# A change to a kernel

A Trainium2 kernel in raw Bass. Each change is traced through the code before it is run; then its result is given, and at the end why.

## The inputs

The reference program's inputs, by name, type and shape:

~~~text
x: float32 [4, 256, 128]
ctx_1024: float32 [4, 256, 128]
mask_1x1xSxS2_ik0: int32 [1, 1, 256, 256]
mask_BxS2_bk0: bool [4, 256]
L0_xattn_w_q: float32 [128, 128]
L0_xattn_b_q: float32 [128]
L0_xattn_w_k: float32 [128, 128]
L0_xattn_b_k: float32 [128]
L0_xattn_w_v: float32 [128, 128]
L0_xattn_b_v: float32 [128]
L0_xattn_w_o: float32 [128, 128]
L0_xattn_b_o: float32 [128]
L0_ffn_classifier_weight: float32 [40, 128]
L0_ffn_e_score_correction_bias: float32 [40]
L0_ffn_gate_up_proj: float32 [40, 128, 128]
L0_ffn_down_proj: float32 [32, 128, 64]
L1_xattn_Wq: float32 [128, 128]
L1_xattn_bq: float32 [128]
L1_xattn_Wk: float32 [128, 128]
L1_xattn_bk: float32 [128]
L1_xattn_Wo: float32 [128, 128]
L1_xattn_bo: float32 [128]
L1_ffn_scale: float32 [128]
L1_ffn_centroids: float32 [8, 128]
L1_ffn_up_w: float32 [8, 128, 512]
L1_ffn_down_w: float32 [8, 256, 128]
~~~

## The kernel

This version passes the check below. Parts that the changes do not touch are left out, as marked.

~~~python
import math
from contextlib import ExitStack
import numpy as np
import concourse.bass as bass
from concourse import mybir
F32 = mybir.dt.float32
F32R = mybir.dt.float32r
BF16 = mybir.dt.bfloat16
I32 = mybir.dt.int32
U8 = mybir.dt.uint8
ALU = mybir.AluOpType
ACT = mybir.ActivationFunctionType
AX = mybir.AxisListType
P = 128
B, S, D = 4, 256, 128
T = B * S
TILES = T // P
QT = S // P
H0, DK = 16, 8
PAIRS = H0 // 2
# ... lines 21 to 25 left out
UNITS = 16
CHUNK = UNITS * P
GROUPS, GT = 2, 512
# ... lines 29 to 37 left out
DOWN_LAG = 3
N_DENSE = GROUPS * UNITS
LOW_ON_DVE = N_DENSE - 1
HID = CHUNK // E1
BLOCKS = GT // P + E1 - 1
ROW = 264
# ... lines 44 to 48 left out
for _name, _n in (("bq", 1), ("bqr", 1), ("bk", 1), ("bkr", 1), ("wq", D), ("wqr", D), ("wk", D), ("wkr", D),
                  ("wv", D), ("wo", D), ("wq1", D), ("wk1", D), ("wo1", D), ("cls", E_ALL), ("cent", E1),
                  ("bq1", 1), ("bk1", 1), ("scale", 1)):
# ... lines 52 to 57 left out
def misc_uses():
    uses = []
    for s in range(SLOTS):
        uses += [t for t in slot_tasks(s) if t[0] in MISC_READER]
    for n in range(2 * N_DENSE):
# ... lines 63 to 87 stand in the diff
        return [("kproj", 0), ("xT", 0), ("qproj", 0), ("kproj", 1), ("xT", 1), ("qproj", 1), ("vproj", 0)]
    if s == PAIRS - 1:
        tasks.append(("vproj", 1))
    for b in range(B):
        for name, at in PREP.items():
            if b > 1 and s == PAIRS * (b - 2) + at:
# ... lines 94 to 98 left out
def tail_tasks(s, b):
    return [(name, b) for name, at in TAIL.items() if s == PAIRS * b + B_START + PAIRS + 1 + at]
def unit_tasks(n, late):
# ... lines 102 to 110 stand in the diff
    uses = misc_uses()
    k = uses.index(task)
    return sum(1 for t in uses[:k + 1] if MISC_READER[t[0]] == MISC_READER[task[0]])
def build(nc, x, ctx_t, ctx_tok, mask_q, mask_k, pad, small, rows, experts, ident, rope, sel, sort, fill, out):
    with ExitStack() as ctx:
        def sb(name, shape, dt=F32):
            return ctx.enter_context(nc.sbuf_tensor(name, shape, dt))
        def sem(name):
            return ctx.enter_context(nc.semaphore(name))
        psum = ctx.enter_context(nc.psum_tensor("psum", [P, 8, 512], F32))
        row_blocks = [nc.dram_tensor(f"row_blocks{g}", [BLOCKS * P, ROW], F32, kind="Internal").ap() for g in range(GROUPS)]
# ... lines 122 to 136 left out
        ropet = sb("ropet", [P, 4, S])
# ... lines 138 to 143 left out
        late = sb("late", [P, 4096])
# ... lines 145 to 148 left out
        xnT = sb("xnT", [P, 2, S])
        early = sb("early", [P, 6144])
# ... lines 151 to 180 left out
        cls32 = xnT
        wT = sb("wT", [P, T], BF16)
        ws0 = sb("ws0", [P, 3, 2, CHUNK], F32R)
        we = big[:, :].rearrange("p (h n) -> p h n", h=2)
        xs = sb("xs", [P, 2, T], F32R)
# ... lines 186 to 195 stand in the diff
        pT1 = [[halves[1][:, a, :].rearrange("p (k q) -> p k q", k=QT) for a in range(2)],
               [ctxn[:, :, :, :].rearrange("p a t d -> p (a t d)").rearrange("p (k q) -> p k q", k=QT), ctxnT[:, :, :]]]
        nm1 = sb("nm1", [P, 2, QT])
        sum1 = sb("sum1", [P, 2, QT])
        row_tok = late[:, 0:4 * ROW].rearrange("p (t c) -> p t c", c=ROW)
        sortc = sb("sortc", [P, SORT_COLS])
        row_blk = [t.rearrange("p (j c) -> p j c", c=ROW) for t in (
            early[:, 2560:2560 + BLOCKS * ROW],
            late[:, 4 * ROW:4 * ROW + BLOCKS * ROW])]
# ... lines 205 to 207 left out
        place_i = sb("place_i", [P, GROUPS, 4], I32)
        token_i = sb("token_i", [P, GROUPS, BLOCKS], I32)
        weight_i = sb("weight_i", [P, GROUPS, BLOCKS], I32)
# ... lines 211 to 223 left out
        so_le = so[:, 160:160 + BLOCKS * E1].rearrange("p (j e) -> p j e", e=E1)
        so_n, so_first, so_end = so[:, 248:256], so[:, 256:264], so[:, 264:272]
        so_expert = so[:, 276:276 + BLOCKS]
        in_x, in_x1, in_xrest, in_ctx0, in_ctx, in_qkw, in_small, in_ident, in_rope, in_ropek, in_mask, in_rows, in_pad, in_late = (
            sem(n) for n in ("in_x", "in_x1", "in_xrest", "in_ctx0", "in_ctx", "in_qkw", "in_small", "in_ident", "in_rope", "in_ropek",
                             "in_mask", "in_rows", "in_pad", "in_late"))
        ones_rows = sem("ones_rows")
        in_raw = [sem(f"in_raw{i}") for i in range(12)]
        scratch_k = [sem(f"scratch_k{b}") for b in range(B)]
        scratch_q = [sem(f"scratch_q{b}") for b in range(B)]
# ... lines 234 to 240 stand in the diff
            sem(n) for n in ("blk_u", "blk_h", "blk_y", "blk_xhi", "blk_silu", "blk_hid", "blk_hhi", "blk_hlo", "blk_out"))
        dve_self, pool_self, act_self = sem("dve_self"), sem("pool_self"), sem("act_self")
        misc_full, misc_dve, misc_act = sem("misc_full"), sem("misc_dve"), sem("misc_act")
        consts_ready, masks_ready, norm_stats, normed = (sem(n) for n in ("consts_ready", "masks_ready", "norm_stats", "normed"))
        maxes_read = sem("maxes_read")
        hidden_ready, up_read, nm1_ready, dve_consts, qk_ready, routed, x4_ready = (
            sem(n) for n in ("hidden_ready", "up_read", "nm1_ready", "dve_consts", "qk_ready",
                             "routed", "x4_ready"))
        last_lo_ready, csum_done = sem("last_lo_ready"), sem("csum_done")
        rw_ready, skip_normed, rms_ready, shift_ready = (
            sem(n) for n in ("rw_ready", "skip_normed", "rms_ready", "shift_ready"))
        rstd_ready, qks_ready, pool_consts, wsplit, lo_ready, acc4_ready = (
            sem(n) for n in ("rstd_ready", "qks_ready", "pool_consts", "wsplit", "lo_ready", "acc4_ready"))
        exps_done, pv_evicted, act_exp_rt, silu_ready, hi_ready, y_evicted, whi_ready, xsq_done, qhi_ready = (
            sem(n) for n in ("exps_done", "pv_evicted", "act_exp_rt", "silu_ready", "hi_ready", "y_evicted",
                             "whi_ready", "xsq_done", "qhi_ready"))
        notfull_done, scores_max, scores_exp, pv_done, gates_done, wb_done, y_done = (
            sem(n) for n in ("notfull_done", "scores_max", "scores_exp", "pv_done", "gates_done", "wb_done", "y_done"))
# ... lines 259 to 264 left out
        def small_w(name):
            return sm[:, SM[name][0]:SM[name][1]]
# ... lines 267 to 291 left out
        def _(sp):
# ... lines 293 to 296 left out
            sp.dma_start(id32[:, :], ident).then_inc(in_ident, 16)
            sp.dma_start(sm[:, 0:SMALL_QK], small[:, 0:SMALL_QK]).then_inc(in_qkw, 16)
            sp.dma_start(ctxT[:, 0:S], ctx_t[:, 0:S]).then_inc(in_ctx0, 16)
            sp.dma_start(ropet[:, 2:4, :], rope[:, 2:4, :]).then_inc(in_ropek, 16)
            sp.dma_start(maskq_i[:, 0, :, :], mask_q).then_inc(in_mask, 16)
            sp.dma_start(maskq_i[:, 1, :, :], mask_k).then_inc(in_mask, 16)
            sp.dma_start(ropet[:, 0:2, :], rope[:, 0:2, :]).then_inc(in_rope, 16)
            x_batches(1, 2, in_x1)
            sp.dma_start(ctxT[:, S:T], ctx_t[:, S:T]).then_inc(in_ctx, 16)
            sp.dma_start(sm[:, SMALL_QK:SMALL], small[:, SMALL_QK:SMALL]).then_inc(in_small, 16)
            sp.dma_start(rowb[:, :], rows.to_broadcast([P, ROWS])).then_inc(in_rows, 16)
            def late_loads():
                x_batches(2, B, in_xrest)
                sp.dma_start(sg[:, :, :], sel[:, 0:1024]).then_inc(in_late, 16)
                sp.dma_start(h32[:, :, :], sel[:, 1024:2048]).then_inc(in_late, 16)
                sp.dma_start(pad8, pad.to_broadcast([P, T])).then_inc(in_pad, 16)
                sp.dma_start(ctxk[:, :, :], ctx_tok.rearrange("(t p) d -> p t d", p=P)).then_inc(in_late, 16)
            def stack_batch(b):
# ... lines 315 to 320 left out
                def read_both(t, r, first):
                    src = qk_scratch[b, r, t].rearrange("l (d j) q -> (l d) (j q)", j=PAIRS)
                    sp.dma_start(rows_of(t, r, first), src).then_inc(stack_in[b], 16)
                def read_turned(r):
                    src = qk_scratch[b, r, 0].rearrange("l (d j) q -> l d (j q)", j=PAIRS)
                    for half in range(2):
                        sp.dma_start(rows_of(0, r, 16)[8 * half:8 * (half + 1), :], src[1 - half]).then_inc(stack_in[b], 16)
                sp.wait_ge(qks_ready, 2 * b + 1)
                write(1, scratch_k[b])
                sp.wait_ge(scratch_k[b], 32)
                if b >= 3:
                    sp.wait_ge(scores_exp, PAIRS * (b - 2))
                read_both(1, 0, 0)
                sp.wait_ge(qks_ready, 2 * b + 2)
# ... lines 335 to 338 left out
                sp.wait_ge(scratch_q[b], 32)
# ... lines 340 to 342 left out
            def maxrow_batch(b):
                sp.wait_ge(misc_dve, misc_reads(("maxT", b)))
                for r in range(2):
                    sp.dma_start(stacks[64 * r + 32:64 * r + 33, 0, b % 3, :, :].bitcast(F32),
# ... lines 347 to 352 left out
                            late_loads()
                    if name == "maxT":
                        maxrow_batch(b)
# ... lines 356 to 362 stand in the diff
                sp.dma_start(row_blk[g][:, 0:4, :], blocks_of[:, 0:4, :]).then_inc(blocks_in[g][0], 16)
                sp.dma_start(row_blk[g][:, 4:BLOCKS, :], blocks_of[:, 4:BLOCKS, :]).then_inc(blocks_in[g][1], 16)
        @block.gpsimd
        def _(pool):
# ... lines 367 to 380 left out
            def inv_sqrt(n, at):
                pool.wait_ge(norm_stats, n + 1)
                then(nc.gpsimd.tensor_scalar_add(veps[:, at, :], mv[:, at, :, 1], LN_EPS))
                nc.gpsimd.tensor_tensor(rstd[:, at, :], veps[:, at, :], half[:, 0, :], ALU.pow).then_inc(rstd_ready, 1)
# ... lines 385 to 436 left out
            def late_task(name, b):
                if name == "oproj":
                    inv_sqrt(ln_index(1, b), ln_index(1, b) % 2)
                if name in ("part0", "part1", "part2"):
                    split_routing(b, int(name[-1]))
                if name == "yT":
                    inv_sqrt_group(ln_index(2, b))
                if name == "oproj1":
                    rms_factor(b)
                if name == "skip":
                    inv_sqrt_group(ln_index(3, b))
                    skip_shift(b)
                if name == "rank":
                    pool.wait_ge(skip_normed, 2 * (b + 1))
                    if b == 0:
                        pool.wait_ge(wsplit, 24)
                    else:
# ... lines 454 to 467 stand in the diff
                        late_task(name, b)
                if n < LOW_ON_DVE:
                    pool.wait_ge(hi_ready, n + 1)
                    nc.gpsimd.tensor_tensor(hs(n)[:, 1, :], h32[:, n % 2, :], hs(n)[:, 0, :].bitcast(F32),
                                            ALU.subtract).then_inc(lo_ready, 1)
# ... lines 473 to 488 stand in the diff
            def unpack_selectors():
                act.wait_ge(in_late, 48)
                nc.scalar.copy(seln[:, 0:8, :], sg[:, :, :].rearrange("p a (b n) -> p (a b) n", n=P))
# ... lines 492 to 509 left out
            def evict(task, dst, src, bias=None):
                act.wait_ge(misc_full, misc_index(task) + 1)
                if bias is None:
                    nc.scalar.copy(dst, src).then_inc(misc_act, 1)
                else:
                    nc.scalar.activation(dst, src, ACT.Identity, bias=bias).then_inc(misc_act, 1)
            def misc_task(name, b):
                task = (name, b)
                m = misc_bank(task) if name in MISC_READER else None
                if name == "xT":
                    evict(task, xnT[:, b % 2, :], m[:, 0:S])
# ... lines 521 to 526 left out
                elif name == "ctxT":
                    evict(task, ctxnT[:, b % 2, :], m[:, 0:S])
                elif name == "logits":
                    act.wait_ge(misc_dve, misc_reads(task))
                    for t in range(QT):
                        last = nc.scalar.activation(rt_e[:, t, :], rt_s[:, t, :], ACT.Exp,
# ... lines 533 to 539 stand in the diff
                    evict(task, q1T[b][:, :, :].rearrange("p b q -> p (b q)"), m, small_w("bq1"))
                elif name in ("s1", "s1_"):
                    k = int(name == "s1_")
                    act.wait_ge(nm1_ready, 2 * b + k + 1)
                    for t in range(QT):
# ... lines 545 to 552 stand in the diff
                    act.wait_ge(shift_ready, b + 1)
                    a = int(name != "dist")
                    for t in range(QT):
# ... lines 556 to 558 left out
                elif name == "xT4":
                    act.wait_ge(misc_dve, misc_reads(task))
                    nc.scalar.activation(xsq[:, :, :], cls32[:, :, :], ACT.Square).then_inc(xsq_done, 1)
                elif name in ("xb0", "xb1", "xb2"):
                    c = int(name[-1])
                    n_cols = P * (min(4 * c + 4, BLOCKS) - 4 * c)
                    act.wait_ge(misc_full, misc_index(task) + 1)
                    if b == 1:
                        act.wait_ge(blk_u, BLOCKS)
                    nc.scalar.activation(xbT[c][:, 0, 0:n_cols], m[:, 0:n_cols], ACT.Identity,
                                         scale=small_w("scale")).then_inc(blk_xhi, 1)
# ... lines 570 to 602 left out
            for n in range(N_DENSE):
                act.wait_ge(gates_done, n + 1)
# ... lines 605 to 612 left out
                if n == UNITS + DOWN_LAG - 1:
                    act.wait_ge(y_done, UNITS)
                    nc.scalar.copy(yT[:, :], psum[:, 5, :]).then_inc(y_evicted, 1)
                for late in range(2):
                    for name, b in unit_tasks(n, late):
                        misc_task(name, b)
            hidden_high(N_DENSE - 1)
            act.wait_ge(y_done, N_DENSE)
            act.wait_ge(misc_full, misc_index(("yT", 0)) + 1)
            nc.scalar.copy(yT[:, :], psum[:, 5, :]).then_inc(y_evicted, 1)
# ... lines 623 to 629 stand in the diff
                        act.wait_ge(blk_u, n + 1)
                        if n >= 2:
                            act.wait_ge(blk_hid, n - 1)
                        nc.scalar.activation(sg[:, n % 2, 0:HID], psum[:, n % 2, 0:HID], ACT.Silu).then_inc(blk_silu, 1)
                    if 1 <= i <= BLOCKS:
                        n = BLOCKS * g + i - 1
# ... lines 636 to 642 stand in the diff
            own = [0]
            def then(ins):
                own[0] += 1
                ins.then_inc(dve_self, 1)
                dve.wait_ge(dve_self, own[0])
            def norm_begin(at, src):
                for t in range(QT):
                    last = nc.vector.bn_stats(stats[:, at, t, :], src[:, t, :])
                then(last)
                for t in range(QT):
                    last = nc.vector.bn_aggr(mv[:, at, t, :], stats[:, at, t, :])
# ... lines 654 to 702 left out
            def misc_task(name, b):
# ... lines 704 to 709 left out
                if name in ("qproj", "kproj"):
# ... lines 711 to 713 left out
                    nc.vector.scalar_tensor_tensor(rot[:, b % 2, t, 1, :], m[:, S:2 * S], small_w(names[1]),
                                                   ropet[:, 2 * t + 1, :], ALU.add,
                                                   ALU.mult).then_inc(misc_dve, 1)
                    dve.wait_ge(misc_dve, misc_reads(task))
# ... lines 718 to 725 left out
                elif name == "vproj":
# ... lines 727 to 732 left out
                    last.then_inc(misc_dve, 1)
# ... lines 734 to 736 left out
                elif name == "maxT":
                    nc.vector.tensor_copy(maxrow[:, b % 2, :], m[0:16, 0:S]).then_inc(misc_dve, 1)
                    dve.wait_ge(misc_dve, misc_reads(task))
                elif name in ("ctx0", "ctx1"):
# ... lines 741 to 743 left out
                    nc.vector.tensor_tensor(ctxn[:, b % 2, t, :].rearrange("p (h d) -> p h d", d=DK), v[:, :, 0:DK],
                                            rden[:, t, :].unsqueeze(2).to_broadcast([P, H0, DK]),
                                            ALU.mult).then_inc(misc_dve, 1)
                elif name == "oproj":
                    then(nc.vector.tensor_tensor(x_in[:, 2 * b:2 * b + 2, :], x_in[:, 2 * b:2 * b + 2, :],
                                                 rowb[:, ROW_BO:ROW_BO + D].unsqueeze(1).to_broadcast([P, QT, D]), ALU.add))
                    nc.vector.tensor_tensor(xres[:, b % 2, :, :], x_in[:, 2 * b:2 * b + 2, :],
                                            m[:, 0:QT * D].rearrange("p (t d) -> p t d", t=QT), ALU.add).then_inc(misc_dve, 1)
                    dve.wait_ge(misc_dve, misc_reads(task))
# ... lines 753 to 755 left out
                elif name == "xT2":
# ... lines 757 to 759 left out
                    nc.vector.tensor_tensor(xs[:, 1, cols], m[:, 0:S], xs[:, 0, cols].bitcast(F32),
                                            ALU.subtract).then_inc(misc_dve, 1)
                elif name == "logits":
                    then(nc.vector.tensor_copy(rt_s[:, :, :], m[:, 0:64 * QT].rearrange("p (t e) -> p t e", t=QT)[:, :, 0:E_ALL]))
                    nc.vector.tensor_reduce(rt_neg[:, :], m[:, 0:64 * QT].rearrange("p (t e) -> p t e", t=QT)[:, :, 0:E_ALL],
                                            AX.X, ALU.max, negate=True).then_inc(misc_dve, 1)
                    dve.wait_ge(misc_dve, misc_reads(task))
# ... lines 767 to 794 left out
                elif name == "wT":
                    if b == 0:
                        dve.wait_ge(pool_consts, 1)
                    nc.vector.tensor_copy(wT[0:W_PARTS * E_ROUTED, S * b:S * (b + 1)], m[0:W_PARTS * E_ROUTED, 0:S]).then_inc(misc_dve, 1)
                elif name == "yT":
                    nc.vector.tensor_tensor(acc[:, 4 * b:4 * b + 4, :], acc[:, 4 * b:4 * b + 4, :],
                                            m.rearrange("p (t d) -> p t d", t=4), ALU.add).then_inc(misc_dve, 1)
                    dve.wait_ge(misc_dve, misc_reads(task))
                    norm_begin_group(lambda t: acc[:, 4 * b + t, :])
                elif name == "norm2":
# ... lines 805 to 810 left out
                    if b == 0:
                        dve.wait_ge(in_sort, 16)
                        nc.vector.tensor_copy(before16[:, :], sortc[:, 0:P])
                    dve.wait_ge(normed, 2 * B + b + 1)
                    nc.vector.tensor_tensor(acc[:, 4 * b:4 * b + 4, :], acc[:, 4 * b:4 * b + 4, :],
                                            rowb[:, ROW_BO1:ROW_BO1 + D].unsqueeze(1).to_broadcast([P, 4, D]),
                                            ALU.add).then_inc(dve_self, 1)
                    own[0] += 1
# ... lines 819 to 824 stand in the diff
                    then(nc.vector.reciprocal(sum1[:, :, :], sum1[:, :, :]))
                    for t in range(4):
                        last = nc.vector.scalar_tensor_tensor(
                            xres[:, t // 2, t % 2, :], m[:, D * t:D * (t + 1)], sum1[:, t // 2, t % 2:t % 2 + 1],
                            acc[:, 4 * b + t, :], ALU.mult, ALU.add)
                    last.then_inc(misc_dve, 1)
                    dve.wait_ge(misc_dve, misc_reads(task))
                    norm_begin_group(lambda t: xres[:, t // 2, t % 2, :])
                elif name == "norm3":
# ... lines 834 to 836 left out
                    else:
                        dve.wait_ge(rows_out, 64)
# ... lines 839 to 844 left out
                elif name == "xT4":
                    x32 = cls32[:, :, :].rearrange("p a q -> p (a q)")
                    nc.vector.tensor_scalar(x32, m, small_w("scale"), None, ALU.mult).then_inc(misc_dve, 1)
                elif name in ("xb0", "xb1", "xb2"):
# ... lines 849 to 851 left out
                    nc.vector.scalar_tensor_tensor(xbT[c][:, 1, 0:n_cols], m[:, 0:n_cols], small_w("scale"),
                                                   xbT[c][:, 0, 0:n_cols].bitcast(F32), ALU.mult,
                                                   ALU.subtract).then_inc(misc_dve, 1)
                elif name == "dist":
# ... lines 856 to 865 left out
                    last.then_inc(misc_dve, 1)
                elif name == "rank":
# ... lines 868 to 875 left out
                    nc.vector.scalar_tensor_tensor(so_pos, so_first.unsqueeze(1).to_broadcast([P, 4, E1]), float(P), before,
                                                   ALU.mult, ALU.add).then_inc(misc_dve, 1)
                    dve.wait_ge(misc_dve, misc_reads(task))
                    then(nc.vector.tensor_tensor(so_mine, so_pos, oh16[:, 0:4, :], ALU.mult))
                    nc.vector.tensor_reduce(place_i[:, b, :], so_mine, AX.X, ALU.max).then_inc(place_ready, 1)
# ... lines 881 to 922 left out
            for n in range(N_DENSE):
# ... lines 924 to 932 left out
                for late in range(2):
                    for name, b in unit_tasks(n, late):
# ... lines 935 to 937 left out
                    nc.vector.tensor_tensor(hs(n)[:, 1, :], h32[:, n % 2, :], hs(n)[:, 0, :].bitcast(F32),
                                            ALU.subtract).then_inc(last_lo_ready, 1)
            dve.wait_ge(lo_ready, LOW_ON_DVE)
# ... lines 941 to 947 stand in the diff
                        dve.wait_ge(blk_silu, n + 1)
                        if n >= 2:
                            dve.wait_ge(blk_h, n - 1)
                        nc.vector.tensor_tensor(h32[:, n % 2, 0:HID], sg[:, n % 2, 0:HID], psum[:, n % 2, HID:2 * HID],
                                                ALU.mult).then_inc(blk_hid, 1)
                    if 1 <= i <= BLOCKS:
                        n = BLOCKS * g + i - 1
# ... lines 955 to 961 stand in the diff
                        dve.wait_ge(blocks_in[g][1], 16)
                        nc.vector.tensor_copy(token_i[:, g, :], row_blk[g][:, :, 2 * D]).then_inc(token_ready, 1)
                    if i >= 2:
                        n, j = BLOCKS * g + i - 2, i - 2
                        dve.wait_ge(blk_y, n + 1)
                        y = psum[:, 5 - n % 2, 0:2 * D]
                        then(nc.vector.tensor_tensor(row_blk[g][:, j, D:2 * D], row_blk[g][:, j, D:2 * D], y[:, D:2 * D], ALU.add))
                        nc.vector.tensor_tensor(row_blk[g][:, j, D:2 * D], row_blk[g][:, j, D:2 * D], y[:, 0:D],
                                                ALU.add).then_inc(blk_out, 1)
        @block.tensor
        def _(pe):
            uses = misc_uses()
            def claim(task):
                k = uses.index(task)
                if k >= 2:
                    prev = uses[k - 2]
                    pe.wait_ge(misc_dve if MISC_READER[prev[0]] == "dve" else misc_act, misc_reads(prev))
                return misc_bank(task)
            def mm(o, w, r, start=True, stop=True):
                return nc.tensor.matmul(o, w, r, start=start, stop=stop, skip_group_check=True)
            def split3(o, wh, wl, xh, xl, start, stop):
                mm(o, wh, xh, start, False)
                mm(o, wh, xl, False, False)
                return mm(o, wl, xh, False, stop)
            def misc_task(name, b):
# ... lines 987 to 999 left out
                elif name == "qproj":
                    pe.wait_ge(misc_act, misc_reads(("xT", b)))
# ... lines 1002 to 1021 left out
                elif name == "ctxT":
                    pe.wait_ge(misc_dve, misc_reads(("ctx1", b)))
                    for t in range(QT):
                        last = nc.tensor.transpose(m[:, P * t:P * (t + 1)], ctxn[:, b % 2, t, :], id32[:, :])
                elif name == "oproj":
                    pe.wait_ge(misc_act, misc_reads(("ctxT", b)))
# ... lines 1028 to 1034 left out
                elif name == "logits":
                    pe.wait_ge(misc_dve, misc_reads(("xT2", b)))
                    for t in range(QT):
                        last = mm(m[:, 64 * t:64 * t + E_ALL], cls32[:, b % 2, P * t:P * (t + 1)], small_w("cls"))
# ... lines 1039 to 1042 left out
                elif name == "yT":
                    pe.wait_ge(y_evicted, b + 1)
                    for t in range(4):
                        last = nc.tensor.transpose(m[:, P * t:P * (t + 1)], yT[:, P * t:P * (t + 1)], id32[:, :])
                elif name == "xT3":
# ... lines 1048 to 1050 left out
                elif name == "q1":
                    pe.wait_ge(misc_act, misc_reads(("xT3", b)))
                    last = mm(m, small_w("wq1"), xT3[b][:, :, :].rearrange("p b q -> p (b q)"))
                elif name in ("s1", "s1_"):
                    k = int(name == "s1_")
                    pe.wait_ge(misc_act, misc_reads(("q1", b)))
# ... lines 1057 to 1063 stand in the diff
                    for k in range(QT):
                        for t in range(QT):
# ... lines 1066 to 1072 stand in the diff
                            last = mm(m[:, S * a:S * (a + 1)], ctxk[:, QT * (2 * b + a) + k, :], pT1[b][a][:, k, :],
                                      k == 0, k == QT - 1)
                elif name == "oproj1":
                    pe.wait_ge(misc_act, misc_reads(("pv1", b)))
                    for t in range(4):
                        last = mm(m[:, D * t:D * (t + 1)], q1T[b][:, t // 2, P * (t % 2):P * (t % 2 + 1)], small_w("wo1"))
                elif name == "xT4":
# ... lines 1080 to 1082 left out
                elif name in ("xb0", "xb1", "xb2"):
                    c = int(name[-1])
                    pe.wait_ge(blocks_in[b][min(c, 1)], 16)
                    for j in range(4 * c, min(4 * c + 4, BLOCKS)):
                        last = nc.tensor.transpose(m[:, P * (j - 4 * c):P * (j - 4 * c + 1)], row_blk[b][:, j, 0:D], id32[:, :])
                elif name == "rank":
                    pe.wait_ge(misc_dve, misc_reads(("dist", b)))
                    last = mm(m[:, 0:5 * E1], before16[:, :], oh16[:, :, :].rearrange("p t e -> p (t e)"), True, False)
                    for t in range(4):
                        last = mm(m[:, E1 * (t + 1):5 * E1], all16[:, :], oh16[:, t, :].unsqueeze(1).to_broadcast([P, 4 - t, E1]),
                                  False, t == 3)
                elif name == "dist":
# ... lines 1095 to 1110 left out
            for s in range(SLOTS):
# ... lines 1112 to 1150 left out
                if t >= 1 and t % 2 == 0:
# ... lines 1152 to 1154 left out
                    if quad % QUADS == 0:
                        pe.wait_ge(misc_dve, misc_reads(("vproj", pb)))
# ... lines 1157 to 1169 left out
                if s == PAIRS + 2:
                    pe.wait_ge(consts_ready, 1)
                    mm(psum[:, BANK_NOTFULL, 0:E1], ones[:, :], c2[:, 1, :]).then_inc(csum_done, 1)
            def down(n):
                g, u = n // UNITS, n % UNITS
                pe.wait_ge(hi_ready, n + 1)
                if n < LOW_ON_DVE:
                    pe.wait_ge(lo_ready, n + 1)
                else:
                    pe.wait_ge(last_lo_ready, n - LOW_ON_DVE + 1)
                if u == 0 and n > 0:
                    pe.wait_ge(y_evicted, g)
                if n == 0:
                    pe.wait_ge(pv_evicted, 2 * B)
                cols = slice(P * u, P * (u + 1))
                split3(psum[:, 5, :], ws0[:, 2, 0, cols], ws0[:, 2, 1, cols], hs(n)[:, 0, :], hs(n)[:, 1, :],
                       u == 0, u == UNITS - 1).then_inc(y_done, 1)
            for n in range(N_DENSE):
                g, u = n // UNITS, n % UNITS
                toks = slice(GT * g, GT * (g + 1))
                if u == 0:
                    pe.wait_ge(misc_dve, misc_reads(("xT2", 2 * g + 1)))
# ... lines 1192 to 1200 left out
                split3(psum[:, 2 + n % 2, :], up[:, 0, :], up[:, 1, :], xs[:, 0, toks], xs[:, 1, toks],
                       True, True).then_inc(gates_done, 1)
                for task in unit_tasks(n, 0):
                    misc_task(*task)
                if n >= DOWN_LAG:
                    down(n - DOWN_LAG)
                if u == 0:
                    pe.wait_ge(misc_dve, misc_reads(("wT", 2 * g + 1)))
                    if n == 0:
                        pe.wait_ge(pv_evicted, 2 * B - 1)
                if n >= 1:
                    pe.wait_ge(hidden_ready, n)
# ... lines 1213 to 1220 stand in the diff
                    weight_i[0:1, g, :], engines=(mybir.EngineType.PE,), min_val=0, max_val=(E1 - 1) * EXPERT_W,
                    skip_runtime_bounds_check_because="clamped to the last expert where it is stored")[1]
            def block_up(g, j, at):
                n = BLOCKS * g + j
                pe.wait_ge(misc_dve, misc_reads((f"xb{j // 4}", g)))
                if n == 0:
                    pe.wait_ge(hidden_ready, N_DENSE)
# ... lines 1228 to 1230 left out
                wh, wl = (we[:, l, bass.ds(at, UP_W)] for l in range(2))
                xh, xl = (xbT[j // 4][:, l, P * (j % 4):P * (j % 4 + 1)] for l in range(2))
                mm(psum[:, n % 2, :], xh, wh, True, False)
                mm(psum[:, n % 2, :], xh, wl, False, False)
                mm(psum[:, n % 2, :], xl, wh, False, True).then_inc(blk_u, 1)
# ... lines 1236 to 1242 left out
            def block_down(n, at):
                pe.wait_ge(blk_hlo, n + 1)
                if n == 0:
                    pe.wait_ge(y_evicted, GROUPS)
                if n >= 2:
                    pe.wait_ge(blk_out, n - 1)
                y = psum[:, 5 - n % 2, :]
                w = we[:, :, UP_W:][:, :, bass.ds(at, DOWN_W)]
                for k in range(2):
# ... lines 1252 to 1269 stand in the diff
def rope_tables():
    inv = (1.0 / 10000.0 ** (np.arange(0, DK, 2, dtype=np.float32) / DK)).astype(np.float32)
    f = np.arange(S, dtype=np.float32)[None, :] * np.concatenate([inv, inv])[:, None]
    cos, sin = np.cos(f), np.sin(f)
    sign = np.array([-1.0] * (DK // 2) + [1.0] * (DK // 2), np.float32)[:, None]
    one = np.stack([cos / math.sqrt(DK), sign * sin / math.sqrt(DK), cos, sign * sin], axis=1)
    return np.tile(np.repeat(one, PAIRS, axis=0), (2, 1, 1)).astype(np.float32)
SORT_FULL, SORT_LESS, SORT_BLOCK = P, P + 32, P + 96
SORT_TOKEN = SORT_BLOCK + BLOCKS * E1
SORT_COLS = SORT_TOKEN + 4
def sort_tables():
    m = np.zeros((P, SORT_COLS), np.float32)
    m[:, 0:P] = np.triu(np.ones((P, P)), 1)
    m[:, SORT_FULL:SORT_FULL + 32] = np.tile(P * np.arange(4), E1)
    m[:, SORT_LESS:SORT_LESS + 64] = np.tril(np.ones((E1, E1)), -1).reshape(-1)
    m[:, SORT_BLOCK:SORT_BLOCK + BLOCKS * E1] = np.repeat(np.arange(BLOCKS), E1)
    m[:, SORT_TOKEN:] = P * np.arange(4)[None, :] + np.arange(P)[:, None]
    return m
def selectors():
    m = np.zeros((P, UNITS, P), np.float32)
    for u in range(UNITS):
# ... lines 1291 to 1294 left out
def kernel(x, ctx_1024, mask_1x1xSxS2_ik0, mask_BxS2_bk0, L0_xattn_w_q, L0_xattn_b_q, L0_xattn_w_k, L0_xattn_b_k,
# ... lines 1296 to 1303 left out
    heads = DK * np.arange(H0).reshape(PAIRS, 2).T
    plain = (heads[:, None, :] + np.arange(DK)[None, :, None]).reshape(-1)
    turned = (heads[:, None, :] + swap[None, :, None]).reshape(-1)
    wq, wk, bq, bk = a(L0_xattn_w_q), a(L0_xattn_w_k), a(L0_xattn_b_q), a(L0_xattn_b_k)
    small = np.concatenate([
        bq[plain][:, None], bq[turned][:, None], bk[plain][:, None], bk[turned][:, None], wq[plain].T, wq[turned].T,
        wk[plain].T, wk[turned].T, a(L0_xattn_w_v).T, a(L0_xattn_w_o).T, a(L1_xattn_Wq).T, a(L1_xattn_Wk).T,
        a(L1_xattn_Wo).T, a(L0_ffn_classifier_weight).T, a(L1_ffn_centroids).T, a(L1_xattn_bq)[:, None],
        a(L1_xattn_bk)[:, None], a(L1_ffn_scale)[:, None]], axis=1)
    rows = np.concatenate([a(L0_xattn_b_v), a(L0_xattn_b_o), a(L1_xattn_bo), a(L0_ffn_e_score_correction_bias)])[None]
    gu = a(L0_ffn_gate_up_proj)[:E_ROUTED].reshape(E_ROUTED, 2, 64, D)
    up1 = a(L1_ffn_up_w).reshape(E1, D, 2, CHUNK // E1)
    experts = np.stack([
        gu[:, 0].transpose(2, 0, 1).reshape(D, CHUNK),
        gu[:, 1].transpose(2, 0, 1).reshape(D, CHUNK),
        a(L0_ffn_down_proj).transpose(0, 2, 1).reshape(UNITS, P, D).transpose(1, 0, 2).reshape(P, CHUNK),
        *np.concatenate([up1[:, :, ::-1].transpose(1, 0, 2, 3).reshape(D, E1, UP_W),
                         a(L1_ffn_down_w).reshape(E1, 2, P, D).transpose(2, 0, 1, 3).reshape(P, E1, DOWN_W)],
                        axis=2).reshape(P, 3, CHUNK).transpose(1, 0, 2)], axis=1)
    mask = a(mask_1x1xSxS2_ik0)[0, 0]
    arrays = {
        "x": a(x).reshape(T, D), "ctx_t": a(ctx_1024).reshape(T, D).T, "ctx_tok": a(ctx_1024).reshape(T, D),
# ... lines 1326 to 1332 stand in the diff
    out = nc.dram_tensor("out", (T, D), F32, kind="ExternalOutput").ap()
    build(nc, *aps, out)
    result = run(nc, [arrays], core_ids=[0])
    return result.results[0]["out"].reshape(B, S, D)
~~~

## The check

Each version is built for the chip and then run in the instruction-level simulator with its race detector on. The run must end, and the outputs must be finite and agree with the reference within bounds. A version can fail by a data race, a semaphore race, a deadlock, NaN or inf, wrong values, a read of memory that it has not written, or a refusal by the build. The simulator fills memory that was never written with NaN and refuses most reads of bytes that still belong to an earlier tile.

## Change 1, to the kernel above

~~~diff
--- before.py
+++ after.py
@@ -63,25 +63,27 @@
         uses += [t for t in unit_tasks(n // 2, n % 2) if t[0] in MISC_READER]
     for g in range(GROUPS):
         for at in range(2 * (BLOCKS + 2)):
-            uses += [t for t in block_tasks(g, at) if t[0] in MISC_READER]
+            uses += [t for t in block_tasks(g, "pe", at) if t[0] in MISC_READER]
     return uses
 MISC_READER = {
     "xT": "act", "qproj": "dve", "kproj": "dve", "vproj": "dve", "maxT": "dve", "ctx0": "dve",
     "ctx1": "dve", "ctxT": "act", "oproj": "dve", "xT2": "dve", "logits": "dve", "wT": "dve", "yT": "dve",
-    "k1proj": "act", "xT3": "act", "q1": "act", "s1": "act", "s1_": "act", "pT": "act", "pT_": "act", "pv1": "act",
+    "k1proj": "act", "xT3": "act", "q1": "act", "s1": "act", "s1_": "act", "pT": "act", "pT_": "dve", "pv1": "act",
     "oproj1": "dve", "xT4": "dve", "dist": "dve", "rank": "dve",
     "xb0": "dve", "xb1": "dve", "xb2": "dve",
 }
 PREP = {"norm0": 8, "kproj": 9, "xT": 9, "qproj": 10, "vproj": 12}
 TAIL = {"ctx0": 0, "ctx1": 0, "ctxT": 1, "oproj": 2, "norm": 4, "xT2": 5, "logits": 6, "route": 7, "route1": 8,
         "route2": 9, "part0": 9, "part1": 10, "part2": 11, "wT": 13}
-SECOND = {"yT": 6, "k1proj": 7, "norm2": 7, "xT3": 9, "q1": 10, "s1": 11, "s1_": 11, "pT": 13, "pT_": 13, "pv1": 14,
-          "oproj1": 16, "norm3": 17, "skip": 18, "xT4": 19, "dist": 21, "rank": 24, "rows0": 27, "rows1": 28, "rows2": 29,
-          "rows3": 30}
-BESIDE_BLOCKS = ({"yT": 0, "norm2": 0, "xb0": 0, "k1proj": 0, "xT3": 0, "q1": 1, "s1": 1, "s1_": 1, "xb1": 3, "pT": 3,
-                  "pT_": 3, "pv1": 4, "oproj1": 4, "norm3": 5, "xb2": 5, "skip": 6, "xT4": 7, "dist": 7, "rank": 9, "rows0": 9,
-                  "rows1": 9, "rows2": 9, "rows3": 9},
-                 {"xb0": 0, "xb1": 1, "xb2": 3})
+SECOND = {"yT": 7, "norm2": 9, "xT3": 11, "q1": 13, "s1": 15, "s1_": 15, "pT": 17, "pT_": 17, "pv1": 19, "oproj1": 21,
+          "norm3": 23, "skip": 24, "xT4": 25, "dist": 27, "rank": 29}
+KEYS_AT = (5, 6)
+ENGINES = ("pe", "act", "dve", "pool")
+BESIDE_BLOCKS = ({"yT": (0, 0, 0, 0), "norm2": (0, 0, 0, 0), "xT3": (0, 0, 0, 0), "q1": (0, 0, 0, 0), "xb0": (0, 0, 0, 0),
+                  "s1": (0, 0, 0, 0), "s1_": (0, 0, 0, 0), "pT": (1, 0, 0, 0), "pT_": (2, 0, 0, 0), "pv1": (2, 1, 1, 1),
+                  "oproj1": (3, 3, 1, 1), "xb1": (3, 3, 3, 3), "norm3": (3, 3, 3, 3), "skip": (4, 4, 4, 4), "xT4": (8, 8, 8, 8),
+                  "dist": (10, 10, 10, 10), "rank": (12, 12, 12, 12), "xb2": (13, 13, 13, 13), "rows": (12, 12, 12, 12)},
+                 {"xb0": (0, 0, 0, 0), "xb1": (1, 1, 1, 1), "xb2": (3, 3, 3, 3)})
 def slot_tasks(s):
     tasks = []
     if s == 0:
@@ -102,9 +104,11 @@
     g, u = n // UNITS, n % UNITS
     if g == 0:
         return [task for b in range(B) for task in tail_tasks(SLOTS + u, b)] if late else []
-    return [(name, 0) for name, at in SECOND.items() if at == 2 * u + late]
-def block_tasks(g, at):
-    return [(name, g if name.startswith("xb") else 1) for name, when in BESIDE_BLOCKS[g].items() if when == at]
+    return [("k1proj", b) for b in range(GROUPS) if KEYS_AT[b] == 2 * u + late] + [
+        (name, 0) for name, at in SECOND.items() if at == 2 * u + late]
+def block_tasks(g, engine, at):
+    k = ENGINES.index(engine)
+    return [(name, g if name.startswith("xb") else 1) for name, when in BESIDE_BLOCKS[g].items() if when[k] == at]
 def misc_index(task):
     return misc_uses().index(task)
 def misc_reads(task):
@@ -186,10 +190,10 @@
         sg = early[:, 0:1024].rearrange("p (n t) -> p n t", n=2)
         h32 = early[:, 1024:2048].rearrange("p (n t) -> p n t", n=2)
         yT = early[:, 2048:2560]
-        k1T = ropet[:, 0:2, :]
+        k1T = [ropet[:, 0:2, :], ropet[:, 2:4, :]]
         halves = [t.rearrange("p (n t) -> p n t", n=2) for t in (early[:, 3584:4608], early[:, 4608:5632])]
         xT3 = [t.rearrange("p (n q) -> p n q", n=2) for t in (early[:, 2560:3072], wT[:, :].bitcast(F32))]
-        q1T = [early[:, 3072:3584].rearrange("p (n q) -> p n q", n=2), ropet[:, 2:4, :]]
+        q1T = [early[:, 3072:3584].rearrange("p (n q) -> p n q", n=2), xnT]
         sm1 = [[halves[0][:, a, :].rearrange("p (t k) -> p t k", t=QT) for a in range(2)],
                [maskb[:, :, :, :].rearrange("p a t k -> p (a t k)").bitcast(F32).rearrange("p (t k) -> p t k", t=QT),
                 x_in[:, 0:4, :].rearrange("p t d -> p (t d)").rearrange("p (t k) -> p t k", t=QT)]]
@@ -234,7 +238,8 @@
         stack_in = [sem(f"stack_in{b}") for b in range(B)]
         maxrow_in = [sem(f"maxrow_in{b}") for b in range(B)]
         out_done = sem("out_done")
-        in_sort, filled, rows_out, out_rows = (sem(n) for n in ("in_sort", "filled", "rows_out", "out_rows"))
+        in_sort, rows_out, out_rows = (sem(n) for n in ("in_sort", "rows_out", "out_rows"))
+        filled = [sem(f"filled{g}") for g in range(GROUPS)]
         blocks_in = [[sem(f"blocks_in{g}{c}") for c in range(2)] for g in range(GROUPS)]
         place_ready, weight_ready, token_ready = (sem(n) for n in ("place_ready", "weight_ready", "token_ready"))
         blk_u, blk_h, blk_y, blk_xhi, blk_silu, blk_hid, blk_hhi, blk_hlo, blk_out = (
@@ -356,7 +361,10 @@
             sp.dma_start(sortc[:, :], sort).then_inc(in_sort, 16)
             sp.wait_ge(exps_done, A_SLOTS)
             for g in range(GROUPS):
-                sp.dma_start(row_blocks[g], fill.to_broadcast([BLOCKS * P, ROW])).then_inc(filled, 16)
+                for j in range(BLOCKS):
+                    sp.wait_ge(gates_done, UNITS * g + j + 1)
+                    sp.dma_start(row_blocks[g][P * j:P * (j + 1), :].rearrange("(a r) c -> a (r c)", a=16),
+                                 fill.rearrange("(a r) c -> a (r c)", a=16)).then_inc(filled[g], 16)
             for g in range(GROUPS):
                 sp.wait_ge(rows_out, 64 * (g + 1))
                 blocks_of = row_blocks[g].rearrange("(j p) c -> p j c", p=P)
@@ -454,14 +462,20 @@
                         pool.wait_ge(rows_out, 64)
                     nc.gpsimd.tensor_tensor(row_tok[:, :, D:2 * D], xres[:, :, :, :].rearrange("p a t d -> p (a t) d"),
                                             xn[:, :, :, :].rearrange("p a t d -> p (a t) d"), ALU.add).then_inc(acc4_ready, 1)
-                if name.startswith("rows"):
-                    t = int(name[-1])
-                    if t == 0:
-                        pool.wait_ge(filled, 16 * GROUPS)
-                        pool.wait_ge(acc4_ready, b + 1)
-                        pool.wait_ge(place_ready, b + 1)
-                    nc.gpsimd.indirect_dma_start(row_blocks[b], bass.IndirectOffsetOnAxis(ap=place_i[:, b, t:t + 1], axis=0),
+            def rows_to_blocks(g):
+                pool.wait_ge(filled[g], 16 * BLOCKS)
+                pool.wait_ge(acc4_ready, g + 1)
+                pool.wait_ge(place_ready, g + 1)
+                for t in range(4):
+                    nc.gpsimd.indirect_dma_start(row_blocks[g], bass.IndirectOffsetOnAxis(ap=place_i[:, g, t:t + 1], axis=0),
                                                  row_tok[:, t, :], None).then_inc(rows_out, 16)
+            def block_out(g, j):
+                if j == 0:
+                    pool.wait_ge(token_ready, g + 1)
+                pool.wait_ge(blk_out, BLOCKS * g + j + 1)
+                nc.gpsimd.indirect_dma_start(out, bass.IndirectOffsetOnAxis(ap=token_i[:, g, j:j + 1], axis=0),
+                                             row_blk[g][:, j, D:2 * D], None, bounds_check=T - 1,
+                                             oob_is_err=False).then_inc(out_rows, 16)
             for n in range(N_DENSE):
                 for late in range(2):
                     for name, b in unit_tasks(n, late):
@@ -473,16 +487,19 @@
                     if wi < 24 and n % 2 == 1:
                         split_weights(wi)
                         wi += 1
+            rows_to_blocks(0)
             for at in range(2 * (BLOCKS + 2)):
-                for name, b in block_tasks(0, at):
-                    late_task(name, b)
-            for g in range(GROUPS):
-                pool.wait_ge(token_ready, g + 1)
-                for j in range(BLOCKS):
-                    pool.wait_ge(blk_out, BLOCKS * g + j + 1)
-                    nc.gpsimd.indirect_dma_start(out, bass.IndirectOffsetOnAxis(ap=token_i[:, g, j:j + 1], axis=0),
-                                                 row_blk[g][:, j, D:2 * D], None, bounds_check=T - 1,
-                                                 oob_is_err=False).then_inc(out_rows, 16)
+                for name, b in block_tasks(0, "pool", at):
+                    if name == "rows":
+                        rows_to_blocks(1)
+                    else:
+                        late_task(name, b)
+                if at >= 7 and at % 2 == 1 and (at - 7) // 2 < BLOCKS:
+                    block_out(0, (at - 7) // 2)
+            for j in range(BLOCKS - 1, BLOCKS):
+                block_out(0, j)
+            for j in range(BLOCKS):
+                block_out(1, j)
             pool.wait_ge(out_rows, 16 * GROUPS * BLOCKS)
         @block.scalar
         def _(act):
@@ -533,7 +550,7 @@
                                                     bias=rt_neg[:, t:t + 1], accum_out=rt_sum[:, t:t + 1])
                     last.then_inc(act_exp_rt, 1)
                 elif name == "k1proj":
-                    evict(task, k1T[:, :, :].rearrange("p b k -> p (b k)"), m, small_w("bk1"))
+                    evict(task, k1T[b].rearrange("p b k -> p (b k)"), m, small_w("bk1"))
                 elif name == "xT3":
                     evict(task, xT3[b][:, :, :].rearrange("p b q -> p (b q)"), m)
                 elif name == "q1":
@@ -545,8 +562,8 @@
                         last = nc.scalar.activation(sm1[b][k][:, t, :], m[:, S * t:S * (t + 1)], ACT.Exp,
                                                     bias=nm1[:, k, t:t + 1], accum_out=sum1[:, k, t:t + 1])
                     last.then_inc(misc_act, 1)
-                elif name in ("pT", "pT_"):
-                    evict(task, pT1[b][int(name == "pT_")], m.rearrange("p (k q) -> p k q", k=QT))
+                elif name == "pT":
+                    evict(task, pT1[b][0], m.rearrange("p (k q) -> p k q", k=QT))
                 elif name == "pv1":
                     evict(task, q1T[b][:, :, :].rearrange("p b q -> p (b q)"), m)
                 elif name in ("dist", "rank"):
@@ -623,7 +640,7 @@
             act.wait_ge(hidden_ready, N_DENSE)
             for g in range(GROUPS):
                 for i in range(BLOCKS + 2):
-                    for name, b in block_tasks(g, 2 * i):
+                    for name, b in block_tasks(g, "act", 2 * i):
                         misc_task(name, b)
                     if i < BLOCKS:
                         n = BLOCKS * g + i
@@ -636,7 +653,7 @@
                         act.wait_ge(blk_h, n + 1)
                         nc.scalar.copy(hbT[:, n % 2, 0, :, :], psum[:, 2 + n % 2, 0:HID].rearrange("p (k q) -> p k q", k=2)
                                        ).then_inc(blk_hhi, 1)
-                    for name, b in block_tasks(g, 2 * i + 1):
+                    for name, b in block_tasks(g, "act", 2 * i + 1):
                         misc_task(name, b)
         @block.vector
         def _(dve):
@@ -819,6 +836,8 @@
                 elif name in ("s1", "s1_"):
                     nc.vector.tensor_reduce(nm1[:, int(name == "s1_"), :], m.rearrange("p (t k) -> p t k", t=QT), AX.X,
                                             ALU.max, negate=True).then_inc(nm1_ready, 1)
+                elif name == "pT_":
+                    nc.vector.tensor_copy(pT1[b][1], m.rearrange("p (k q) -> p k q", k=QT)).then_inc(misc_dve, 1)
                 elif name == "oproj1":
                     dve.wait_ge(misc_act, misc_reads(("pv1", b)))
                     dve.wait_ge(dve_self, own[0])
@@ -941,7 +960,7 @@
             dve.wait_ge(y_done, N_DENSE)
             for g in range(GROUPS):
                 for i in range(BLOCKS + 2):
-                    for name, b in block_tasks(g, 2 * i):
+                    for name, b in block_tasks(g, "dve", 2 * i):
                         misc_task(name, b)
                     if i < BLOCKS:
                         n = BLOCKS * g + i
@@ -955,7 +974,7 @@
                         dve.wait_ge(blk_hhi, n + 1)
                         nc.vector.tensor_tensor(hbT[:, n % 2, 1, :, :], psum[:, 2 + n % 2, 0:HID].rearrange("p (k q) -> p k q", k=2),
                                                 hbT[:, n % 2, 0, :, :].bitcast(F32), ALU.subtract).then_inc(blk_hlo, 1)
-                    for name, b in block_tasks(g, 2 * i + 1):
+                    for name, b in block_tasks(g, "dve", 2 * i + 1):
                         misc_task(name, b)
                     if i == 2:
                         dve.wait_ge(blocks_in[g][0], 16)
@@ -1057,7 +1076,7 @@
                     pe.wait_ge(consts_ready, 1)
                     mm(m, ones16, padneg[0:1, 2 * b + k, :].unsqueeze(1).to_broadcast([1, QT, S]), True, False)
                     for t in range(QT):
-                        last = mm(m[:, S * t:S * (t + 1)], q1T[b][:, k, P * t:P * (t + 1)], k1T[:, k, :], False, t == QT - 1)
+                        last = mm(m[:, S * t:S * (t + 1)], q1T[b][:, k, P * t:P * (t + 1)], k1T[b][:, k, :], False, t == QT - 1)
                 elif name in ("pT", "pT_"):
                     a = int(name == "pT_")
                     pe.wait_ge(misc_act, misc_reads(("s1_" if a else "s1", b)))
@@ -1066,7 +1085,8 @@
                             last = nc.tensor.transpose(m[:, S * k + P * t:S * k + P * (t + 1)],
                                                        sm1[b][a][:, t, P * k:P * (k + 1)], id32[:, :])
                 elif name == "pv1":
-                    pe.wait_ge(misc_act, misc_reads(("pT_", b)))
+                    pe.wait_ge(misc_act, misc_reads(("pT", b)))
+                    pe.wait_ge(misc_dve, misc_reads(("pT_", b)))
                     pe.wait_ge(in_late, 48)
                     for a in range(2):
                         for k in range(QT):
@@ -1213,8 +1233,6 @@
                 mm(psum[:, 4, :], seln[:, u, :], wT[:, toks]).then_inc(wb_done, 1)
                 for task in unit_tasks(n, 1):
                     misc_task(*task)
-            for n in range(N_DENSE - DOWN_LAG, N_DENSE):
-                down(n)
             def weights_of(g):
                 pe.wait_ge(weight_ready, g + 1)
                 return nc.values_load_multi_w_load_instructions(
@@ -1252,18 +1270,21 @@
                     mm(y[:, 0:2 * D], hbT[:, n % 2, 0, k, :], w[:, :, D * k:D * (k + 1)], k == 0, False)
                     last = mm(y[:, 0:D], hbT[:, n % 2, 1, k, :], w[:, 0, D * k:D * (k + 1)], False, k == 1)
                 last.then_inc(blk_y, 1)
+            for n in range(N_DENSE - DOWN_LAG, N_DENSE - 1):
+                down(n)
+            weight_at = weights_of(0)
+            down(N_DENSE - 1)
             for g in range(GROUPS):
-                weight_at = None
+                if g == 1:
+                    weight_at = weights_of(1)
                 for i in range(BLOCKS + 2):
-                    for task in block_tasks(g, 2 * i):
+                    for task in block_tasks(g, "pe", 2 * i):
                         misc_task(*task)
-                    if i == 0:
-                        weight_at = weights_of(g)
                     if i < BLOCKS:
                         block_up(g, i, weight_at[i])
                     if 1 <= i <= BLOCKS:
                         hidden_turned(BLOCKS * g + i - 1)
-                    for task in block_tasks(g, 2 * i + 1):
+                    for task in block_tasks(g, "pe", 2 * i + 1):
                         misc_task(*task)
                     if i >= 2:
                         block_down(BLOCKS * g + i - 2, weight_at[i - 2])
@@ -1326,7 +1347,7 @@
         "mask_q": mask.reshape(QT, P, S).transpose(1, 0, 2), "mask_k": mask.T.reshape(QT, P, S).transpose(1, 0, 2),
         "pad": a(mask_BxS2_bk0).reshape(1, T), "small": small, "rows": rows, "experts": experts,
         "ident": np.eye(P, dtype=np.float32), "rope": rope_tables(), "sel": selectors(),
-        "sort": sort_tables(), "fill": np.where(np.arange(ROW) == 2 * D, 4.0 * T, 0.0).astype(np.float32)[None]}
+        "sort": sort_tables(), "fill": np.tile(np.where(np.arange(ROW) == 2 * D, 4.0 * T, 0.0).astype(np.float32), (P, 1))}
     arrays = {k: np.ascontiguousarray(v) for k, v in arrays.items()}
     nc = bacc.Bacc("TRN2", target_bir_lowering=False, num_devices=1)
     aps = [nc.dram_tensor(k, v.shape, mybir.dt.from_np(v.dtype), kind="ExternalInput").ap() for k, v in arrays.items()]
~~~

### Trace

1. Hunks in order.
 - `misc_uses` takes the "pe" schedule. `MISC_READER["pT_"]` becomes "dve".
 - `SECOND` is spread out and `KEYS_AT` puts both `k1proj` tasks into dense group 1. `BESIDE_BLOCKS` holds one position per engine (pe, act, dve, pool).
 - `k1T` becomes two views of `ropet`; `q1T[1]` moves to `xnT`, the alias of `cls32`.
 - `filled` is one semaphore per group. SP fills in 11 DMAs per group, paced by `gates_done`.
 - Pool: `rows_to_blocks` and `block_out` helpers; output scatters are interleaved with block tasks.
 - ACT drops `pT_`, DVE gains it, and PE's `pv1` waits on both.
 - PE: `down(29..31)` moves after the helper definitions, with `weights_of(0)` before `down(31)`.
 - Host: `fill` becomes 128 rows.

2. Constants. `so_n` is 248:256, so E1 = 8, and BLOCKS = 512/128 + 8 - 1 = 11. Block positions run `at` 0..25, `i` 0..12.

3. Do the per-engine orders agree with the misc counters? PE's order in group 0 is yT, xT3, q1, xb0, s1, s1_ (at 0); pT (1); pT_, pv1 (2); oproj1, xb1 (3); xT4 (8); dist (10); rank (12); xb2 (13). DVE's increments come as yT, xb0, pT_, oproj1, xb1, xT4, dist, rank, xb2, the PE subsequence. ACT's come as xT3, q1, s1, s1_, pT, pv1, also the subsequence. `misc_reads` therefore counts the right evictions.

4. Does some engine wait at an early position for a task PE reaches later, in a cycle?
 - ACT, at 0, waits for pT, which PE issues at 1, after `block_up(0)`. That needs `xb0` read by DVE and `hidden_ready`, neither behind ACT's pT. PE's pT needs only s1 from ACT, which is earlier.
 - DVE, at 0, waits for pT_, which PE issues at 2. PE has no `hidden_turned` at i = 0, so it gets there. Claiming pT_ needs s1_, already evicted by ACT.
 - ACT then takes `blk_u` 1, writes silu(0) and waits at 1 for pv1. PE's pv1 stands at 2, before `block_up(1)`, and needs pT and pT_. Both are reached.
 - DVE does `blk_hid` for block 0, then waits at 1 for oproj1. PE reaches oproj1 at 3, past `hidden_turned(0)`, whose hidden product is already made. The pv1 it needs is ACT's position 1. This closes.
 - ACT at i = 1 does silu(1), needing `blk_u` 2, and the hi copy, needing `blk_h` 1; PE does both before at 3. DVE's hid(1) comes after oproj1 and before PE needs it in `hidden_turned(1)` at i = 2.

5. Middle and late tasks. xT4, dist and rank stand at 8, 10, 12 on all engines. xb1 at 3 precedes `block_up(4)` at i = 4; xb2 at 13 precedes `block_up(8)` at i = 8. In group 1, xb0's claim refers to rank, finished earlier.

6. Pool's interleaving. `block_out(0, j)` runs at 7 + 2j: j = 0 at 7, j = 9 at 25, then j = 10 from the loop after it. All 22 scatters are issued and the final wait is 16*22. Before rank at 12, Pool waits for `blk_out` 3, which DVE makes at i = 4. Could DVE need Pool's rank by then? DVE's rank is at i = 6, and the printed DVE lines wait on `rows_out` 64 only, which `rows_to_blocks(0)` supplies before the loop. No cycle appears. For rows(1), `place_ready` 2 comes from DVE's rank at i = 6.

7. Fill. `filled[g]` reaches 16*11 = 176 only when all eleven DMAs have landed, so sharing one semaphore is sound: the Trainium skill's DMA page warns about intermediate values, and here the full total is awaited. SP's last gate is 16 + 10 + 1 = 27, below 32. Each DMA covers 128 rows as [16, 2112] on both sides, and the host array is [128, 264]. Pool's scatter waits on its own group's total, so fill and scatter are ordered.

8. `weights_of(0)` before `down(31)`: can `weight_ready` 1 depend on `down(31)`? rank(0) is at 29, hence n = 30 late, and PE issues it inside the dense loop. The last `place_ready` line is printed; the writer of `weight_i` is in left-out lines after it. Nothing printed ties it to `y_done` 32. `place_ready` itself needs no down. No printed DVE branch uses the removed rows names.

9. `rows_to_blocks(0)` now follows the dense loop. xb0(0) on PE waits `blocks_in[0][0]`, after `down(31)`; Pool's lo(30) needs `hi_ready` 31, while the last low part is DVE's. No circular need.

10. `q1T[1]` on `xnT`. Its earlier contents are read by dist(0) on PE and by ACT's Square. ACT's q1(1) waits for `misc_full` of q1, a later PE matmul; the TensorE page states matmuls complete in program order, so dist(0)'s read is over, and likely the Square's too, if PE's left-out dist lines wait for `xsq_done`. Ordered each time.

11. `k1T[1]` on `ropet[:, 2:4]`: the last rope reads belong to the last projections on DVE, long before n = 19. The dense loop starts after `misc_dve` waits on later tasks. The old use of that region by `q1T[1]` is gone.

12. `pT_` on DVE copies PSUM FP32 to SBUF FP32, [P, 2, 256] each side, legal for VectorE. Destination for b = 1 is `ctxnT`; PE waits on both readers. For b = 0 the destination overlaps `row_blk[0]` (early 2560:5464), but SP's load follows `rows_out` 64, hence `place_ready` from DVE after `pT_`.

13. Is `xres` overwritten by oproj1(1) while Pool's add for group 0 reads it? DVE does xb0(0) first, which PE issues after `blocks_in[0][0]`, after `rows_out` 64, after `acc4_ready`. DVE also waits `lo_ready` 31, which Pool posts after rank(0). Closed.

14. y for group 0: `down(15)` at n = 18, ACT's eviction at n = 18, yT at 7, n = 19. k1proj(0) at n = 18 late comes after ACT's copy. PE's `down(15)` precedes it, so no cycle.

15. Forecast. No printed line yields a cycle, an unordered access or a wrong operand. The riskiest new access is ACT's q1(1) into `xnT`, closed by `misc_full` after PE's dist(0). The residual doubt lies in left-out lines, chiefly the writer of `weight_i`. The version is expected to pass.

Verdict before the run: it passes the check (chance of passing: 74 in 100).

### Result

The version passed the check.

## Why change 1 passed

A near version failed with a semaphore race:

~~~text
SemaphoreRace: Pool (I-474) waits for semaphore $145 filled >= 176, which can be met by SP (I-157) (incremented it to 16), SP (I-159) (incremented it to 32), SP (I-161) (incremented it to 48), SP (I-163) (incremented it to 64), SP (I-165) (incremented it to 80), SP (I-167) (incremented it to 96), SP (I-169) (incremented it to 112), SP (I-171) (incremented it to 128), SP (I-173) (incremented it to 144), SP (I-175) (incremented it to 160), SP (I-177) (incremented it to 176) and also by SP (I-179) (incremented it to 192), SP (I-181) (incremented it to 208), SP (I-183) (incremented it to 224), SP (I-185) (incremented it to 240), SP (I-187) (incremented it to 256), SP (I-189) (incremented it to 2 [cut]
~~~

From that version to this one:

~~~diff
--- before.py
+++ after.py
@@ -239,5 +239,6 @@
         maxrow_in = [sem(f"maxrow_in{b}") for b in range(B)]
         out_done = sem("out_done")
-        in_sort, filled, rows_out, out_rows = (sem(n) for n in ("in_sort", "filled", "rows_out", "out_rows"))
+        in_sort, rows_out, out_rows = (sem(n) for n in ("in_sort", "rows_out", "out_rows"))
+        filled = [sem(f"filled{g}") for g in range(GROUPS)]
         blocks_in = [[sem(f"blocks_in{g}{c}") for c in range(2)] for g in range(GROUPS)]
         place_ready, weight_ready, token_ready = (sem(n) for n in ("place_ready", "weight_ready", "token_ready"))
@@ -364,5 +365,5 @@
                     sp.wait_ge(gates_done, UNITS * g + j + 1)
                     sp.dma_start(row_blocks[g][P * j:P * (j + 1), :].rearrange("(a r) c -> a (r c)", a=16),
-                                 fill.rearrange("(a r) c -> a (r c)", a=16)).then_inc(filled, 16)
+                                 fill.rearrange("(a r) c -> a (r c)", a=16)).then_inc(filled[g], 16)
             for g in range(GROUPS):
                 sp.wait_ge(rows_out, 64 * (g + 1))
@@ -463,5 +464,5 @@
                                             xn[:, :, :, :].rearrange("p a t d -> p (a t) d"), ALU.add).then_inc(acc4_ready, 1)
             def rows_to_blocks(g):
-                pool.wait_ge(filled, 16 * BLOCKS * (g + 1))
+                pool.wait_ge(filled[g], 16 * BLOCKS)
                 pool.wait_ge(acc4_ready, g + 1)
                 pool.wait_ge(place_ready, g + 1)
@@ -496,5 +497,5 @@
                 if at >= 7 and at % 2 == 1 and (at - 7) // 2 < BLOCKS:
                     block_out(0, (at - 7) // 2)
-            for j in range(BLOCKS - 2, BLOCKS):
+            for j in range(BLOCKS - 1, BLOCKS):
                 block_out(0, j)
             for j in range(BLOCKS):
~~~

The place most likely to break is the fill count. SP now issues 11 fill DMAs per group, each behind `sp.wait_ge(gates_done, UNITS * g + j + 1)`. That paces issue and waits for no earlier fill to land.

In the near version all 22 fills added 16 to one `filled`, up to 352, and Pool waited for `16 * BLOCKS * (g + 1)`, which is 176 for group 0. The message lists I-157 to I-177, reaching 176, and then I-179 onwards as increments that can also meet that wait. Increments from group 1's fills could thus stand in for a group 0 fill not yet landed, and `rows_to_blocks(0)` could scatter into rows that the fill then overwrites.

`filled = [sem(f"filled{g}") for g in range(GROUPS)]` with `.then_inc(filled[g], 16)` prevents this. Now 176 is the whole of what can reach `filled[0]`, so `pool.wait_ge(filled[g], 16 * BLOCKS)` has one meaning.

The last hunk of that diff mends something the message does not report. Position 25 already issues `block_out(0, 9)`, so `range(BLOCKS - 2, BLOCKS)` issued it a second time, which made 23 scatters against a final wait for 22.

The rule comes from the message. The Trainium skill's DMA page agrees: DMAs in flight sharing one semaphore can meet a wait early, and only the full count shows that data landed. In the starting kernel one `filled` was safe because `16 * GROUPS` = 32 was the sum of both DMAs.

On a chip. No chip run of this version is shown, and a pass in the simulator leaves that open.

The trace in hindsight. The forecast was right. Step 7 decided it: `filled[g]` reaches 176 only when all eleven DMAs of its group have landed, and Pool awaits that total. Step 15 names `xnT` as the riskiest access, while the near version shows a failure at the fill count.

One sentence of step 8 is false as written: "`place_ready` itself needs no down". The first `place_ready` comes from rank(0), which follows yT(0), and PE's yT waits for `y_evicted` 1, hence for `down(15)`. That does no harm, because `down(15)` runs inside the dense loop at n = 18, as step 14 says, and `down(31)` is not needed. Step 8 also rested on the unprinted writer of `weight_i`, and step 10 on the left-out `dist` lines. The pass settles both doubts for the simulator: no deadlock from `weights_of(0)` before `down(N_DENSE - 1)`, and no race on `xnT`.

To carry over. When one DMA becomes several counted on a semaphore that another group also increments, check that each increment a wait does not count is ordered after that wait or after the increments it counts. A gate on issue that waits for no earlier DMA to land does not separate the groups' completions.
